# A change to a kernel

A Trainium2 kernel in raw Bass. Each change is traced through the code before it is run; then its result is given, and at the end why.

## The inputs

From the reference program:

~~~python
kernel_name = 'mk_adj_preln_d2_adj_256_64c5e9'
_drawn_inputs = setup_inputs
def setup_inputs(seed: int = 0):
    np.random.seed(seed)
    _w = jnp.asarray
    def _rec_inputs():
        import jax
        import jax.numpy as jnp
        _gk = jax.random.key(seed)
        x = -0.0002928 + 1 * jax.random.normal(jax.random.fold_in(_gk, 1), (8, 2048, 256), jnp.float32)
        _w = (1.0 + jnp.arange(2048, dtype=jnp.float32)) ** -0.5
        _w = _w / _w.mean()
        _pij = jnp.clip(0.00195312 * _w[:, None] * _w[None, :], 0.0, 1.0)
        _a = jax.random.uniform(jax.random.fold_in(_gk, 2), (8, 2048, 2048)) < _pij
        adj = _a.astype(jnp.int32)
        return x, adj
    x, adj = _rec_inputs()
    def _L0_gnn_setup():
        import jax, jax.numpy as jnp
        import numpy as np
        NEG_INF = -1000000000.0
        LEAKY_SLOPE = 0.2
        key = jax.random.key(seed)
        k1, k2, k3, k4, k5 = jax.random.split(key, 5)
        B, N, F_in, F_out = (8, 2048, 256, 256)
        x = jax.random.normal(k1, (B, N, F_in), dtype=jnp.float32)
        adj = jax.random.randint(k2, (B, N, N), 0, 2, dtype=jnp.int32)
        W = jax.random.normal(k3, (F_out, F_in), dtype=jnp.float32) * 0.05
        a_src = jax.random.normal(k4, (F_out,), dtype=jnp.float32) * 0.05
        a_dst = jax.random.normal(k5, (F_out,), dtype=jnp.float32) * 0.05
        return {'x': x, 'adj': adj, 'W': W, 'a_src': a_src, 'a_dst': a_dst}
    _L0_gnn_all = _L0_gnn_setup()
    _L0_gnn_in = {k: v for k, v in _L0_gnn_all.items() if k in ('W', 'a_src', 'a_dst', )}
    del _L0_gnn_all
    def _L1_gnn_setup():
        import jax, jax.numpy as jnp
        import numpy as np
        NEG_INF = -9000000000000000.0
        ALPHA = 0.2
        key = jax.random.key(seed)
        k1, k2, k3, k4 = jax.random.split(key, 4)
        B, N, C_IN, C_OUT, H = (8, 2048, 256, 256, 4)
        node_feats = jax.random.normal(k1, (B, N, C_IN), dtype=jnp.float32)
        adj_matrix = jax.random.randint(k2, (B, N, N), 0, 2, dtype=jnp.int32)
        eye = jnp.eye(N, dtype=jnp.int32)[None]
        adj_matrix = jnp.maximum(adj_matrix, eye)
        W = jax.random.normal(k3, (C_OUT, C_IN), dtype=jnp.float32) * (1.414 / np.sqrt(C_IN))
        b = jnp.zeros((C_OUT,), dtype=jnp.float32)
        a = jax.random.normal(k4, (H, 2 * (C_OUT // H)), dtype=jnp.float32) * 0.1
        return {'node_feats': node_feats, 'adj_matrix': adj_matrix, 'W': W, 'b': b, 'a': a}
    _L1_gnn_all = _L1_gnn_setup()
    _L1_gnn_in = {k: v for k, v in _L1_gnn_all.items() if k in ('W', 'b', 'a', )}
    del _L1_gnn_all
    return {
        "x": x,
        "adj": adj,
        "L0_gnn_W": _L0_gnn_in["W"],
        "L0_gnn_a_src": _L0_gnn_in["a_src"],
        "L0_gnn_a_dst": _L0_gnn_in["a_dst"],
        "L1_gnn_W": _L1_gnn_in["W"],
        "L1_gnn_b": _L1_gnn_in["b"],
        "L1_gnn_a": _L1_gnn_in["a"],
    }
def setup_inputs(seed=0):
    import zlib
    import numpy as np
    out = dict(_drawn_inputs(seed))
    spreads = {'L1_gnn_b': (0.0, 0.1)}
    factors = {}
    for name, (base, spread) in spreads.items():
        noise = np.random.default_rng([zlib.crc32(name.encode()), seed]).standard_normal(out[name].shape)
        drawn = base * np.exp(spread * noise) if base else spread * noise
        out[name] = jnp.asarray(drawn.astype(out[name].dtype))
    for name, factor in factors.items():
        out[name] = (out[name] * factor).astype(out[name].dtype)
    return out
~~~

## The kernel

This version passes the check below. Parts that the changes do not touch are left out, as marked.

~~~python
import concourse.bass as bass
from concourse import mybir
from contextlib import ExitStack
def gat_two_layers(nc: bass.Bass, x_in: bass.AP, adj: bass.AP, W0: bass.AP, a0_src: bass.AP, a0_dst: bass.AP,
                   W1: bass.AP, b1: bass.AP, a1: bass.AP, out: bass.AP):
    fp32, bf16, fp16 = mybir.dt.float32, mybir.dt.bfloat16, mybir.dt.float16
    u8, i8, u32, fp8 = mybir.dt.uint8, mybir.dt.int8, mybir.dt.uint32, mybir.dt.float8e4
    ALU, ACT, AX = mybir.AluOpType, mybir.ActivationFunctionType, mybir.AxisListType
    B, N, F = x_in.shape
    P = 128
    KC = F // P
    NJ = N // P
    CH = 4
    NC = NJ // CH
    CI = CH * P
    H = a1.shape[0]
    C = F // H
    E0 = F + 2
    EH = C + 2
    E1 = H * EH
    HEADS = (1, H)
    COLS = (E0, E1)
    RING = 4
    JG = 4
    G = NJ // JG
    HG = H * G
    BRING = 4
    CRING = 2
    AB_GROUPS = [0, 1]
    B_GROUPS = [0, 1, 4, 7, 10, 13]
    LEAD = 4
    CF = C + 1
    NS, NN = 3 * CF, 2 * CF
    ROWS = CH
    LOW = 2.0 ** 11
    LEAKY = 0.2
    EPS = 1e-5
    TINY = 1.2e-38
    CHUNKS = B * NC
    UNITS = P // NJ
    XSLOTS = 2 * NC
    MSLOTS = NC + 2
    def order(do_a, do_b, do_l):
        events = []
        for h in range(H):
            last = h == H - 1
            a = [("A", G * h + i) for i in range(G)] if do_a else [None] * G
            g = [("G", h, i) for i in range(G)] if do_b else [None] * G
            load = [("L", 2, h)] if do_l else []
            ea = [("EA",)] if do_a and last else []
            x1 = [("X1", 0)] if do_a and do_b and last else []
            eb = [("EB", h)] if do_b else []
            if not last:
                events += [a[0], a[1], g[0], g[1], a[2]] + load + [g[2], a[3], g[3]] + eb
            else:
                events += [a[0], a[1], a[2], a[3]] + ea + [g[0], g[1]] + load
                events += [g[2], g[3]] + x1 + eb
        return [e for e in events if e]
    def compared(kind):
        vec = {"A": [], "AB": AB_GROUPS, "B": B_GROUPS}[kind]
        return vec, [i for i in range(HG) if i not in vec]
    def vector_order(kind, events):
        work = [e for e in events if e[0] in ("A", "G", "X1")]
        own = compared(kind)[0]
        out_order = []
        for i, e in enumerate(work):
            nxt = work[i + 1] if i + 1 < len(work) else None
            if e[0] == "A":
                if nxt and nxt[0] == "G" and G * nxt[1] + nxt[2] not in own:
                    out_order += [("N", nxt[1], nxt[2]), e, ("S", nxt[1], nxt[2])]
                else:
                    out_order += [e]
            elif e[0] == "X1":
                out_order += [e]
            elif ("N", e[1], e[2]) not in out_order:
                out_order += [("C0", e[1], e[2])] if G * e[1] + e[2] in own else []
                out_order += [("N", e[1], e[2]), ("S", e[1], e[2])]
            if e[0] == "G" and e[1:] == (1, 0):
                out_order += [("MEAN",)]
        return out_order
    step_a = order(1, 0, 1)
    STEP_A_FIRST, STEP_A, STEP_A_END = step_a, step_a[:4] + [("X1", 1)] + step_a[4:], [("X1", 0)]
    STEP_AB, STEP_AB_NO_LOAD, STEP_B = order(1, 1, 1), order(1, 1, 0), order(0, 1, 0)
    NR = CRING
    ctx = ExitStack()
    with ctx:
        def sb(name, shape, dt=fp32):
            return ctx.enter_context(nc.sbuf_tensor(name, shape, dt))
        def pb(name, shape, dt=fp32):
            return ctx.enter_context(nc.psum_tensor(name, shape, dt))
        def sem(name):
            return ctx.enter_context(nc.semaphore(name))
        AT_TILES = max(BRING * 2 * JG * CI, NJ * E1 * 4)
        AT_C = AT_TILES + RING * CI * 4
        AT_NUMA = AT_C + CRING * JG * CI
        AT_NUMS = AT_NUMA + CH * (F + 1) * 4
        AT_NUMN = AT_NUMS + CH * NS * 4
        shared = sb("shared", [P, AT_NUMN + CH * NN * 4], u8)
        def part(at, size, dt):
            return shared[:, at:at + size].bitcast(dt)
        bits = part(0, BRING * 2 * JG * CI, fp8).rearrange("p (r t j i) -> p r t j i", r=BRING, t=2, j=JG // 2)
        tiles = part(AT_TILES, RING * CI * 4, fp32).rearrange("p (r i) -> p r i", r=RING)
        cmp = part(AT_C, CRING * JG * CI, i8).rearrange("p (r j i) -> p r j i", r=CRING, j=JG // 2)
        numA = part(AT_NUMA, CH * (F + 1) * 4, fp32).rearrange("p (k e) -> p k e", k=CH)
        numS = part(AT_NUMS, CH * NS * 4, fp32).rearrange("p (k e) -> p k e", k=CH)
        numN = part(AT_NUMN, CH * NN * 4, fp32).rearrange("p (k e) -> p k e", k=CH)
        S1 = part(0, NJ * E1 * 4, fp32).rearrange("p (j e) -> p j e", j=NJ)
        yT = part(AT_TILES, 2 * KC * CI * 4, fp32).rearrange("p (s k i) -> p s k i", s=2, k=KC)
        y = part(AT_C, 2 * CH * F * 4, fp32).rearrange("p (s k f) -> p s k f", s=2, k=CH)
        Wn = part(AT_TILES, 2 * KC * F * 4, fp32).rearrange("p (l k f) -> p l k f", l=2, k=KC)
        split = part(AT_NUMS, CH * H * CF * 4, fp32).rearrange("p (j e) -> p j e", e=CF)
        squares = part(AT_NUMS, KC * F * 4, fp32).rearrange("p (k f) -> p k f", k=KC)
        assert AT_C + 2 * CH * F * 4 <= AT_NUMS
        assert 2 * CI <= E1 * 4
        c0 = sb("c0", [P, JG // 2, 2 * CI], u8)
        mask = sb("mask", [P, MSLOTS, NJ // 2, 2 * CI], u8)
        xb = sb("xb", [P, XSLOTS, CH, F])
        S0 = sb("S0", [P, NJ, E0])
        Sw = sb("Sw", [P, NJ, H, 3, CF], bf16)
        Sv = sb("Sv", [P, NJ, H, 2, CF], fp16)
        Rb = sb("Rb", [P, H + 1, CI])
        adj_rows = sb("adj_rows", [P, ROWS, N], fp8)
        WT = [sb("WT0", [P, KC, E0]), sb("WT1", [P, KC, E1])]
        a_cols = sb("a_cols", [P, KC, 2 + 2 * H])
        b_col = sb("b_col", [P, KC])
        bias = sb("bias", [P, E1])
        ident = sb("ident", [P, P])
        mean_h = [sb("mean_h0", [P, E0]), sb("mean_h1", [P, E1])]
        ysum = sb("ysum", [P, 2, KC, NC])
        ysums = sb("ysums", [P, KC])
        stats = sb("stats", [P, 3, CH, 6])
        mv = sb("mv", [P, 3, CH, 2])
        var_eps = sb("var_eps", [P, 3, CH])
        neg_mean = sb("neg_mean", [P, 3, CH])
        half = sb("half", [P, CH])
        minus_half = sb("minus_half", [P, CH])
        minus_one = sb("minus_one", [P, CH])
        alone_now = sb("alone_now", [P, CH])
        rstd = sb("rstd", [P, 2, NC, CH])
        shift = sb("shift", [P, 2, NC, CH])
        w_norm = sb("w_norm", [P, KC])
        b_abs = sb("b_abs", [P, KC])
        f_bound = sb("f_bound", [P, KC])
        scale = sb("scale", [P, H])
        scale_inv = sb("scale_inv", [P, H])
        d_part = [sb("d_part0", [P, 1]), sb("d_part1", [P, H])]
        d_max = [sb("d_max0", [P, 1]), sb("d_max1", [P, H])]
        dd = [sb("dd0", [P, NJ, 1]), sb("dd1", [P, NJ, H])]
        ss = [sb("ss0", [P, NJ, 1]), sb("ss1", [P, NJ, H])]
        w = [sb("w0", [P, NJ, 1]), sb("w1", [P, NJ, H])]
        v = [sb("v0", [P, NJ, 1]), sb("v1", [P, NJ, H])]
        wv = sb("wv", [P, NJ, H])
        R = sb("R", [P, UNITS, NJ])
        R_rows = sb("R_rows", [UNITS * NJ, P])
        Rs = sb("Rs", [P, NJ, H])
        alone = sb("alone", [P, NC, CH])
        denA = sb("denA", [P, CH])
        denB = sb("denB", [P, CH])
        R_dram = nc.dram_tensor("R_dram", [B, UNITS, N], fp32, kind="Internal").ap()
        accA = pb("accA", [P, CH, 512])
        accB = pb("accB", [P, 3, 512])
        misc_ps = pb("misc_ps", [P, 512])
        S_AT = ((0, 0), (0, NS), (1, 0), (2, 0))
        N_AT = ((1, NS), (1, NS + NN), (2, NS), (2, NS + NN))
        def sums(kind, h):
            return accA if kind == "B" and h % 2 == 0 else accB
        names = """w_loaded consts prep_t prep_e bound setup x_loaded0 x_loaded1 x_loaded2 x_loaded3 adj0 adj1 adj2 adj3
            mask_in0 mask_in1 mask_in2 mask_in3
            stats_done0 stats_done1 mv_ready0 mv_ready1 ve_ready0 ve_ready1 rstd_ready0 rstd_ready1
            norm_ready0 norm_ready1 y_ready yt_turned yt_ready feat_done feat_moved0 feat_moved1
            chain exp_ready scaled hv_ready ones_ready s_made s_chain n_made n_high n_rest sw_ready sv_ready
            misc_done misc_used tile_ready tile_free c_ready c0_ready n_ready bits_ready bits_free
            a_moved a_den a_rec a_sum x1_ready mean_added b_moved b_sum b_den x2_ready
            out_done rows_out rb_in0 rb_in1 rb_in2 rb_in3 rb_in4 passed""".split()
        S = {n: sem(n) for n in names}
        x_loaded = [S[f"x_loaded{t}"] for t in range(NC)]
        adj_loaded = [S[f"adj{r}"] for r in range(ROWS)]
        mask_in = [S[f"mask_in{r}"] for r in range(ROWS)]
        rb_in = [S[f"rb_in{u}"] for u in range(H + 1)]
        def of_pair(w, first, count):
            return slice(2 * first + w, 2 * (first + count), 2)
        def heads_view(L, col):
            if L == 0:
                return S0[:, :, F + col:F + col + 1]
            return S1.rearrange("p j (h e) -> p j h e", h=H)[:, :, :, C + col]
        def layer_index(ph, L):
            return 2 * ph if L == 0 else 2 * ph - 1
        def compares_before(kind, n):
            if kind == "B":
                first = NC * (B - 1)
                return [len(ab) * first + len(b) * (n - (NC + first))
                        for ab, b in zip(compared("AB"), compared("B"))]
            return [len(ab) * (n - NC) for ab in compared("AB")]
        def misc_before_layer(kind, ph, L):
            if kind == "A":
                return 0
            return 6 * ph - 3 + (3 if L == 0 else 0)
        def compared_before(kind, n, h):
            own, theirs = [sum(i < G * h + G for i in part_) for part_ in compared(kind)[::-1]]
            before = compares_before(kind, n)
            return before[1] + own, before[0] + theirs
        def wait(eng, s, value):
            if not isinstance(value, int) or value > 0:
                eng.wait_ge(s, value)
        def wait_alone(eng, s, value):
            wait(eng, s, value)
            eng.sem_inc(S["passed"], 1)
        def phases_written_out(eng, features, steps, first_chunk):
            features("A", 0)
            first_chunk()
            steps("A", STEP_A_FIRST, 0, 0)
            for c in range(1, NC):
                steps("A", STEP_A, 0, c)
            steps("A", STEP_A_END, 0, NC - 1)
            for ph in range(1, B):
                features("AB", ph)
                for c in range(NC):
                    steps("AB", STEP_AB if ph < B - 1 or c < NC - 2 else STEP_AB_NO_LOAD, ph, c)
            features("B", B)
            for c in range(NC):
                steps("B", STEP_B, B, c)
        def phases(eng, features, steps, first_chunk=lambda: None):
            features("A", 0)
            first_chunk()
            steps("A", STEP_A_FIRST, 0, 0)
            with eng.Fori(1, NC) as c:
                steps("A", STEP_A, 0, c)
            steps("A", STEP_A_END, 0, NC - 1)
            with eng.Fori(1, B - 1) as ph:
                features("AB", ph)
                with eng.Fori(0, NC - 1) as c:
                    steps("AB", STEP_AB, ph, c)
                steps("AB", STEP_AB, ph, NC - 1)
            features("AB", B - 1)
            with eng.Fori(0, NC - 2) as c:
                steps("AB", STEP_AB, B - 1, c)
            steps("AB", STEP_AB_NO_LOAD, B - 1, NC - 2)
            steps("AB", STEP_AB_NO_LOAD, B - 1, NC - 1)
            features("B", B)
            with eng.Fori(0, NC) as c:
                steps("B", STEP_B, B, c)
        block = ctx.enter_context(nc.Block())
        @block.sync
        def _(sp):
            def load_x(m, t):
                return sp.dma_start(xb[:, m % XSLOTS, :, :].rearrange("p (t w) f -> p t (w f)", w=2),
                                    x_rows[m, :, :, :]).then_inc(x_loaded[t], 16)
            def turn_mask(q):
                for r in range(CH):
                    sp.wait_ge(adj_loaded[r], 16 * q + 16)
                    sp.dma_start_transpose(mask[:, q % MSLOTS, :, :].bitcast(bf16)[:, :, r * P:(r + 1) * P],
                                           adj_rows[:, r, :].bitcast(bf16)).then_inc(mask_in[r], 16)
            x_rows = x_in.rearrange("b (c t p w) f -> (b c) p t (w f)", t=CH // 2, p=P, w=2)
            out_rows = out.rearrange("b (c t p w) f -> (b c) p t (w f)", t=CH // 2, p=P, w=2)
            for L, Wd in enumerate((W0, W1)):
                sp.dma_start(Wn[:, L, :, :], Wd.rearrange("(k p) f -> p k f", p=P)).then_inc(S["w_loaded"], 16)
            sp.wait_ge(S["consts"], 1)
            with nc.allow_non_contiguous_dma("small vectors, once"):
                for col, a in enumerate((a0_dst, a0_src)):
                    sp.dma_start(a_cols[:, :, col], a.rearrange("(k p) -> p k", p=P)).then_inc(S["w_loaded"], 16)
                sp.dma_start(b_col[:, :], b1.rearrange("(k p) -> p k", p=P)).then_inc(S["w_loaded"], 16)
                for h in range(H):
                    p0, k = h * C % P, h * C // P
                    for which in range(2):
                        sp.dma_start(a_cols[p0:p0 + C, k, 2 + 2 * h + which],
                                     a1[h, (1 - which) * C:(2 - which) * C]).then_inc(S["w_loaded"], 16)
            sp.dma_start(bias[:, :].rearrange("p (h e) -> p h e", h=H)[:, :, 0:C],
                         b1.rearrange("(h c) -> h c", h=H).partition_broadcast(P)).then_inc(S["w_loaded"], 16)
            for m in range(XSLOTS):
                if m >= NC:
                    sp.wait_ge(x_loaded[m - NC], 16)
                load_x(m, m % NC)
            def store(m):
                sp.wait_ge(S["x2_ready"], H * m + (H + 1))
                sp.dma_start(out_rows[m, :, :, :],
                             xb[:, m % XSLOTS, :, :].rearrange("p (t w) f -> p t (w f)", w=2)).then_inc(S["out_done"], 16)
                sp.wait_ge(S["out_done"], 16 * m + 16)
            def store_rows(kind, ph, L):
                i, units = layer_index(ph, L), slice(H, H + 1) if L == 0 else slice(0, H)
                sp.wait_ge(S["misc_used"], misc_before_layer(kind, ph, L) + 3)
                sp.dma_start(R_dram[ph - L, units, :].rearrange("u (j p) -> (u j) p", p=P),
                             R_rows[units.start * NJ:units.stop * NJ, :]).then_inc(S["rows_out"], 16)
                sp.wait_ge(S["rows_out"], 16 * i + 16)
            def load_rb(b, c, u):
                sp.dma_start(Rb[:, u, :], R_dram[b, u, c * CI:(c + 1) * CI].partition_broadcast(P)).then_inc(rb_in[u], 16)
            def step(kind, ph, c):
                n = NC * ph + c
                if kind != "A" and c + 1 < NC:
                    for h in range(H):
                        on_act, on_dve = compared_before(kind, n, h)
                        sp.wait_ge(S["c_ready"], on_act)
                        sp.wait_ge(S["c0_ready"], on_dve)
                        load_rb(ph - 1, c + 1, h)
                        if h == H - 2 and kind != "B":
                            sp.wait_ge(S["tile_ready"], NJ * n + NJ)
                            load_rb(ph, c + 1, H)
                elif c + 1 < NC:
                    sp.wait_ge(S["tile_ready"], NJ * n + NJ)
                    load_rb(ph, c + 1, H)
                m = n - NC
                if kind != "A":
                    store(m)
                    if m + XSLOTS < CHUNKS:
                        load_x(m + XSLOTS, c)
                if m + MSLOTS < CHUNKS:
                    turn_mask(m + MSLOTS)
            turn_mask(0)
            for ph in range(B + 1):
                kind = "A" if ph == 0 else "AB" if ph < B else "B"
                if kind != "A":
                    store_rows(kind, ph, 1)
                    for h in range(H):
                        load_rb(ph - 1, 0, h)
                if kind != "B":
                    store_rows(kind, ph, 0)
                    load_rb(ph, 0, H)
                if kind == "A":
                    turn_mask(1)
                for c in range(NC):
                    step(kind, ph, c)
        @block.gpsimd
        def _(pool):
            adj_view = adj.rearrange("b (q t p w) n -> (b q) t w p n", t=CH // 2, p=P, w=2)
            def load_adj(q, r):
                wait(pool, mask_in[r], 16 * q)
                pool.dma_start(adj_rows[:, r, :], adj_view[q, r // 2, r % 2, :, :]).then_inc(adj_loaded[r], 16)
            pool.sem_inc(S["x1_ready"], 1)
            pool.sem_inc(S["norm_ready1"], 1)
            pool.sem_inc(S["x2_ready"], 1)
            pool.memset(a_cols[:, :, :], 0.0).then_inc(S["consts"], 1)
            for r in range(ROWS):
                load_adj(0, r)
            pool.memset(half[:, :], 0.5)
            pool.memset(minus_half[:, :], -0.5)
            pool.memset(minus_one[:, :], -1.0)
            pool.memset(R[:, :, :], 0.0)
            pool.memset(ident[:, :], 0.0).then_inc(S["consts"], 1)
            pool.wait_ge(S["consts"], 2)
            pool.affine_select(out=ident[:, :], in_=ident[:, :], compare_op=ALU.not_equal, fill=1.0, base=0,
                               pattern=[[-1, P]], channel_multiplier=1).then_inc(S["consts"], 1)
            pool.wait_ge(S["bound"], 1)
            pool.tensor_tensor(w_norm[:, :], w_norm[:, :], half[:, 0:KC], ALU.pow).then_inc(S["bound"], 1)
            pool.wait_ge(S["bound"], 4)
            pool.tensor_tensor(scale[:, :], scale_inv[:, :], minus_one[:, 0:H], ALU.pow).then_inc(S["bound"], 1)
            def norm(L, n, slot, place):
                mv_ready, ve_ready = S[f"mv_ready{L}"], S[f"ve_ready{L}"]
                rstd_ready, norm_ready = S[f"rstd_ready{L}"], S[f"norm_ready{L}"]
                if L == 0:
                    wait_alone(pool, norm_ready, n - 1)
                wait_alone(pool, mv_ready, n + 1)
                pool.tensor_scalar(var_eps[:, slot, :], mv[:, slot, :, 1], EPS, None, ALU.add)
                pool.tensor_scalar(neg_mean[:, slot, :], mv[:, slot, :, 0], -1.0, None, ALU.mult)\
                    .then_inc(ve_ready, 1)
                pool.wait_ge(ve_ready, n + 1)
                pool.tensor_tensor(rstd[:, L, place, :], var_eps[:, slot, :], minus_half[:, :], ALU.pow)\
                    .then_inc(rstd_ready, 1)
                pool.wait_ge(rstd_ready, n + 1)
                pool.tensor_tensor(shift[:, L, place, :], rstd[:, L, place, :], neg_mean[:, slot, :], ALU.mult)\
                    .then_inc(norm_ready, 1)
            def features(kind, ph):
                if kind == "A":
                    for t in range(NC):
                        norm(0, t, t % 2, t)
                    return
                if kind == "AB":
                    for t in range(NC):
                        norm(0, NC * ph + t, t % 2, t)
                wait_alone(pool, S["exp_ready"], 4 * ph)
                pool.tensor_tensor(v[1][:, :, :], v[1][:, :, :],
                                   scale[:, :].unsqueeze(1).to_broadcast([P, NJ, H]), ALU.mult)
                pool.tensor_tensor(Rs[:, :, :], R[:, 0:H, :].rearrange("p u j -> p j u"),
                                   scale_inv[:, :].unsqueeze(1).to_broadcast([P, NJ, H]), ALU.mult)\
                    .then_inc(S["scaled"], 1)
                wait_alone(pool, S["scaled"], ph)
                def raw_of(t):
                    return S1[:, CH * t:CH * t + CH, :].rearrange("p j (h e) -> p (j h) e", h=H)[:, :, 0:CF]
                def rest(t):
                    high = Sv[:, CH * t:CH * t + CH, :, 0, :].rearrange("p j h e -> p (j h) e")
                    wait_alone(pool, S["n_high"], NC * (ph - 1) + (t + 1))
                    pool.tensor_tensor(raw_of(t), raw_of(t), high, ALU.subtract).then_inc(S["n_rest"], 1)
                for t in range(NC):
                    wait_alone(pool, S["s_made"], NC * (ph - 1) + (t + 1))
                    vs = v[1][:, CH * t:CH * t + CH, :].rearrange("p j h -> p (j h)").unsqueeze(2)
                    pool.tensor_tensor(raw_of(t), raw_of(t), vs.to_broadcast([P, CH * H, CF]), ALU.mult)\
                        .then_inc(S["n_made"], 1)
                    if t:
                        rest(t - 1)
                rest(NC - 1)
            def steps(kind, events, ph, c):
                n = ph * NC + c
                for e in events:
                    if e[0] == "X1":
                        norm(1, n - e[1], 2, c - e[1])
                    elif e[0] == "EB":
                        h = e[1]
                        g = H * (n - NC) + h
                        xs = xb[:, (n + NC) % XSLOTS, :, h * C:(h + 1) * C]
                        ns, nn = numS[:, :, 0:CF], numN[:, :, 0:CF]
                        def done(i):
                            wait_alone(pool, S["b_sum"], 6 * g + (i + 1))
                        wait_alone(pool, S["b_moved"], g + 2)
                        if h == 0:
                            wait_alone(pool, S["mean_added"], n - (NC - 1))
                        low = numN[:, :, CF:2 * CF]
                        pool.tensor_scalar(low, low, 1 / LOW, None, ALU.mult)
                        pool.tensor_tensor(ns, ns, numS[:, :, CF:2 * CF], ALU.add).then_inc(S["b_sum"], 1)
                        done(0)
                        pool.tensor_tensor(nn, nn, low, ALU.add)
                        pool.tensor_tensor(ns, ns, numS[:, :, 2 * CF:3 * CF], ALU.add).then_inc(S["b_sum"], 1)
                        done(1)
                        r_rows = Rs[:, :, :].rearrange("p (c k) h -> p c k h", k=CH)[:, c, :, h:h + 1]
                        pool.tensor_tensor(nn, nn, r_rows.to_broadcast([P, CH, CF]), ALU.mult)\
                            .then_inc(S["b_sum"], 1)
                        done(2)
                        pool.tensor_tensor(ns, ns, nn, ALU.add).then_inc(S["b_sum"], 1)
                        done(3)
                        pool.tensor_scalar(denB[:, :], ns[:, :, C], TINY, None, ALU.max).then_inc(S["b_sum"], 1)
                        done(4)
                        pool.tensor_tensor(denB[:, :], denB[:, :], minus_one[:, :], ALU.pow)\
                            .then_inc(S["b_sum"], 1)
                        done(5)
                        pool.tensor_tensor(ns[:, :, 0:C], ns[:, :, 0:C],
                                           denB[:, :].unsqueeze(2).to_broadcast([P, CH, C]), ALU.mult)\
                            .then_inc(S["b_den"], 1)
                        wait_alone(pool, S["b_den"], g + 1)
                        pool.tensor_tensor(xs, xs, ns[:, :, 0:C], ALU.add).then_inc(S["x2_ready"], 1)
                    elif e[0] == "L":
                        load_adj(n + e[1], e[2])
            def first_chunk():
                for r in range(ROWS):
                    load_adj(1, r)
            phases_written_out(pool, features, steps, first_chunk)
        @block.scalar
        def _(act):
            act.sem_inc(S["a_moved"], 1)
            act.sem_inc(S["b_moved"], 1)
            for L in range(2):
                for k in range(KC):
                    i = 2 * (KC * L + k)
                    act.wait_ge(S["prep_t"], i + 1)
                    src = accA[:, 0, 0:F]
                    if L == 0:
                        nc.scalar.activation(WT[0][:, k, 0:F], src, ACT.Copy).then_inc(S["prep_e"], 1)
                    else:
                        nc.scalar.activation(WT[1][:, k, :].rearrange("p (h e) -> p h e", h=H)[:, :, 0:C],
                                             src.rearrange("p (h c) -> p h c", h=H), ACT.Copy)\
                            .then_inc(S["prep_e"], 1)
                    act.wait_ge(S["prep_t"], i + 2)
                    if L == 0:
                        nc.scalar.activation(WT[0][:, k, F:F + 2], accA[:, 1, 0:2], ACT.Copy)\
                            .then_inc(S["prep_e"], 1)
                    else:
                        nc.scalar.activation(WT[1][:, k, :].rearrange("p (h e) -> p h e", h=H)[:, :, C:C + 2],
                                             accA[:, 1, 0:2 * H].rearrange("p (h e) -> p h e", h=H), ACT.Copy)\
                            .then_inc(S["prep_e"], 1)
            act.wait_ge(S["prep_t"], 4 * KC + 1)
            nc.scalar.activation(bias[:, :].rearrange("p (h e) -> p h e", h=H)[:, :, C:C + 2],
                                 accA[:, 2, 0:2 * H].rearrange("p (h e) -> p h e", h=H), ACT.Copy)\
                .then_inc(S["prep_e"], 1)
            def move_rows(kind, ph, L):
                i = layer_index(ph, L)
                act.wait_ge(S["misc_done"], misc_before_layer(kind, ph, L) + 3)
                wait(act, S["rows_out"], 16 * i)
                nc.scalar.activation(R_rows[:, :], misc_ps[:, 0:P], ACT.Copy).then_inc(S["misc_used"], 1)
            def norm(ph, L, t, ks=range(CH)):
                f, s = NC * layer_index(ph, L) + t, t % 2
                wait(act, S["yt_turned"], f - 1)
                wait_alone(act, S[f"norm_ready{L}"], NC * (ph - L) + (t + 1 + L))
                for k in ks:
                    nc.scalar.activation(y[:, s, k, :], xb[:, (NC * (ph - L) + t) % XSLOTS, k, :], ACT.Relu,
                                         bias=shift[:, L, t, k:k + 1], scale=rstd[:, L, t, k:k + 1])\
                        .then_inc(S["y_ready"], 1)
            def features(kind, ph):
                def move_yt(L, t):
                    f, s = NC * layer_index(ph, L) + t, t % 2
                    act.wait_ge(S["yt_turned"], f + 1)
                    wait(act, S["feat_done"], CH * (f - 1))
                    for k in range(KC):
                        nc.scalar.activation(yT[:, s, k, :], accA[:, k, :], ACT.Copy,
                                             accum_out=ysum[:, L, k, t:t + 1]).then_inc(S["yt_ready"], 1)
                def move_features(t, ks):
                    for k in ks:
                        act.wait_ge(S["feat_done"], CH * (NC * layer_index(ph, 0) + t) + (k + 1))
                        nc.scalar.activation(S0[:, CH * t + k, :], accA[:, 2 + k % 2, 0:E0], ACT.Copy)\
                            .then_inc(S["feat_moved0"], 1)
                def exps(L):
                    i = layer_index(ph, L)
                    act.wait_ge(S["chain"], 4 * i + 4)
                    nc.scalar.activation(v[L][:, :, :], dd[L][:, :, :], ACT.Exp, scale=LEAKY)\
                        .then_inc(S["exp_ready"], 1)
                    if L == 1:
                        nc.scalar.activation(wv[:, :, :], dd[1][:, :, :], ACT.Exp)
                    nc.scalar.activation(w[L][:, :, :], dd[L][:, :, :], ACT.Exp, scale=1 - LEAKY)
                    units = slice(H, H + 1) if L == 0 else slice(0, H)
                    nc.scalar.activation(R[:, units, :].rearrange("p u j -> p j u"), ss[L][:, :, :], ACT.Exp,
                                         scale=-(1 - LEAKY)).then_inc(S["exp_ready"], 1)
                    act.wait_ge(S["exp_ready"], 2 * i + 2)
                def scale_features(t):
                    for j in range(CH * t, CH * t + CH):
                        nc.scalar.activation(S0[:, j, 0:F], S0[:, j, 0:F], ACT.Copy, scale=v[0][:, j, :])
                    js = slice(CH * t, CH * t + CH)
                    nc.scalar.activation(S0[:, js, F:F + 1], v[0][:, js, :], ACT.Copy).then_inc(S["hv_ready"], 1)
                def low(t):
                    act.wait_ge(S["n_rest"], NC * (ph - 1) + (t + 1))
                    nc.scalar.activation(Sv[:, CH * t:CH * t + CH, :, 1, :].rearrange("p j h e -> p (j h) e"),
                                         S1[:, CH * t:CH * t + CH, :]
                                         .rearrange("p j (h e) -> p (j h) e", h=H)[:, :, 0:CF],
                                         ACT.Copy, scale=LOW).then_inc(S["sv_ready"], 1)
                if kind != "A":
                    move_yt(1, 0)
                    wait(act, S["x1_ready"], NC * ph + 1)
                    norm(ph, 1, 1)
                    for t in range(1, NC):
                        move_yt(1, t)
                        if t + 1 < NC:
                            norm(ph, 1, t + 1)
                        elif kind == "AB":
                            norm(ph, 0, 0)
                if kind == "A":
                    norm(ph, 0, 0)
                if kind == "B":
# ... lines 522 to 555 left out
                def compare(i):
                    h, g, place = i // G, i % G, mine.index(i)
                    slot = place % CRING
                    if first_of[h] == i:
                        act.wait_ge(rb_in[h], 16 * (n - NC) + 16)
                    used = mine[place - CRING] if place >= CRING else mine[place - CRING] - HG
                    act.wait_ge(S["n_ready"], HG * (n - NC) + (NR + used + 1))
                    for jj in range(JG):
                        last = nc.scalar.activation(cmp[:, slot, jj // 2, of_pair(jj % 2, 0, CI)], Rb[:, h, :], ACT.Sign,
                                                    bias=w[1][:, JG * g + jj, h:h + 1], scale=-1.0)
                    last.then_inc(S["c_ready"], 1)
# ... lines 567 to 603 left out
        def _(pe):
            pe.wait_ge(S["consts"], 3)
            pe.wait_ge(S["w_loaded"], 16 * (6 + 2 * H))
            for L in range(2):
                acols = a_cols[:, :, 0:2] if L == 0 else a_cols[:, :, 2:2 + 2 * H]
                na = 2 * HEADS[L]
                for k in range(KC):
                    i = 2 * (KC * L + k)
                    wait(pe, S["prep_e"], i)
                    for o in range(KC):
                        last = nc.tensor.transpose(accA[:, 0, o * P:(o + 1) * P],
                                                   Wn[:, L, o, k * P:(k + 1) * P], ident[:, :])
                    last.then_inc(S["prep_t"], 1)
                    for o in range(KC):
                        last = nc.tensor.matmul(accA[:, 1, 0:na], Wn[:, L, o, k * P:(k + 1) * P],
                                                acols[:, o, :], start=o == 0, stop=o == KC - 1)
                    last.then_inc(S["prep_t"], 1)
            for o in range(KC):
                last = nc.tensor.matmul(accA[:, 2, 0:2 * H], b_col[:, o:o + 1].to_broadcast([P, P]),
                                        a_cols[:, o, 2:2 + 2 * H], start=o == 0, stop=o == KC - 1)
            last.then_inc(S["prep_t"], 1)
            pe.wait_ge(S["bound"], 3)
            for o in range(KC):
                last = nc.tensor.transpose(accA[:, 3, o * P:(o + 1) * P],
                                           f_bound[:, o:o + 1].to_broadcast([P, P]), ident[:, :])
            last.then_inc(S["prep_t"], 1)
            pe.wait_ge(S["prep_e"], 4 * KC + 1)
            def features(kind, ph):
                def turn_y(L, t):
                    f, s = NC * layer_index(ph, L) + t, t % 2
                    wait(pe, S["yt_ready"], 2 * f)
                    for k in range(CH):
                        pe.wait_ge(S["y_ready"], CH * f + (k + 1))
                        for kc in range(KC):
                            last = nc.tensor.transpose(accA[:, kc, k * P:(k + 1) * P],
                                                       y[:, s, k, kc * P:(kc + 1) * P], ident[:, :])
                    last.then_inc(S["yt_turned"], 1)
                def feats(L, t):
                    f, s = NC * layer_index(ph, L) + t, t % 2
                    pe.wait_ge(S["yt_ready"], 2 * f + 2)
                    for k in range(CH):
                        if L == 0 and kind == "AB" and CH * t + k < 2:
                            pe.wait_ge(S["feat_moved1"], CH * NC * ph + (k - 1))
                        elif CH * t + k >= 2:
                            pe.wait_ge(S[f"feat_moved{L}"], CH * NC * (ph - L) + (CH * t + k - 1))
                        for kc in range(KC):
                            last = nc.tensor.matmul(accA[:, 2 + k % 2, 0:COLS[L]], yT[:, s, kc, k * P:(k + 1) * P],
                                                    WT[L][:, kc, :], start=kc == 0, stop=kc == KC - 1)
                        last.then_inc(S["feat_done"], 1)
                def turn_max(L):
                    i, m = layer_index(ph, L), misc_before_layer(kind, ph, L)
                    pe.wait_ge(S["chain"], 4 * i + 1)
                    wait(pe, S["misc_used"], m)
                    for h in range(HEADS[L]):
                        last = nc.tensor.transpose(misc_ps[:, h * P:(h + 1) * P],
                                                   d_part[L][:, h:h + 1].to_broadcast([P, P]), ident[:, :])
                    last.then_inc(S["misc_done"], 1)
                def mean(L):
                    i, m = layer_index(ph, L), misc_before_layer(kind, ph, L)
                    pe.wait_ge(S["chain"], 4 * i + 2)
                    pe.wait_ge(S["misc_used"], m + 1)
                    for kc in range(KC):
                        last = nc.tensor.matmul(misc_ps[:, 0:COLS[L]], ysums[:, kc:kc + 1].to_broadcast([P, P]),
                                                WT[L][:, kc, :], start=kc == 0, stop=kc == KC - 1)
                    last.then_inc(S["misc_done"], 1)
                def turn_rows(L):
                    pe.wait_ge(S["exp_ready"], 2 * layer_index(ph, L) + 2)
                    pe.wait_ge(S["misc_used"], misc_before_layer(kind, ph, L) + 2)
                    nc.tensor.transpose(misc_ps[:, 0:P], R[:, :, :].rearrange("p u j -> p (u j)"), ident[:, :])\
                        .then_inc(S["misc_done"], 1)
# ... lines 674 to 743 left out
        def _(dve):
            dve.sem_inc(S["tile_free"], RING)
            dve.sem_inc(S["bits_free"], BRING)
            dve.sem_inc(S["n_ready"], NR)
            dve.wait_ge(S["w_loaded"], 16 * (6 + 2 * H))
            nc.vector.tensor_tensor(squares, Wn[:, 1, :, :], Wn[:, 1, :, :], ALU.mult).then_inc(S["setup"], 1)
            nc.vector.scalar_tensor_tensor(out=b_abs[:, :], in0=b_col[:, :], scalar=-1.0, in1=b_col[:, :],
                                           op0=ALU.mult, op1=ALU.max).then_inc(S["setup"], 1)
            dve.wait_ge(S["setup"], 2)
            nc.vector.tensor_reduce(w_norm[:, :], squares, AX.X, ALU.add).then_inc(S["bound"], 1)
            dve.wait_ge(S["bound"], 2)
            nc.vector.scalar_tensor_tensor(out=f_bound[:, :], in0=w_norm[:, :], scalar=float(F) ** 0.5,
                                           in1=b_abs[:, :], op0=ALU.mult, op1=ALU.add).then_inc(S["bound"], 1)
            dve.wait_ge(S["prep_t"], 4 * KC + 2)
            nc.vector.tensor_reduce(scale_inv[:, :], accA[:, 3, 0:F].rearrange("p (h c) -> p h c", h=H),
                                    AX.X, ALU.max).then_inc(S["setup"], 1)
            dve.wait_ge(S["setup"], 3)
            nc.vector.tensor_scalar(scale_inv[:, :], scale_inv[:, :], 1.0, 2.0 ** -14, ALU.max, ALU.mult)\
                .then_inc(S["bound"], 1)
            def mean_variance(L, n, slot, used):
                wait_alone(dve, S[f"norm_ready{L}"], used)
                for k in range(CH):
                    last = nc.vector.bn_stats(stats[:, slot, k, :], xb[:, n % XSLOTS, k, :])
                last.then_inc(S[f"stats_done{L}"], 1)
                wait_alone(dve, S[f"stats_done{L}"], n + 1)
                for k in range(CH):
                    last = nc.vector.bn_aggr(mv[:, slot, k, :], stats[:, slot, k, :])
                last.then_inc(S[f"mv_ready{L}"], 1)
            def features(kind, ph):
                def statistics0(t):
                    dve.wait_ge(x_loaded[t], 16 * ph + 16)
                    mean_variance(0, NC * ph + t, t % 2, NC * ph + t - 1)
                def move_features(t):
                    for k in range(CH):
                        g = CH * (NC * layer_index(ph, 1) + t) + k
                        dve.wait_ge(S["feat_done"], g + 1)
                        nc.vector.tensor_tensor(S1[:, CH * t + k, :], accA[:, 2 + k % 2, 0:E1], bias[:, :], ALU.add)\
                            .then_inc(S["feat_moved1"], 1)
                def maxima(L):
                    first = NC * layer_index(ph, L)
                    dve.wait_ge(S[f"feat_moved{L}"], CH * NC * (ph - L + 1))
                    nc.vector.tensor_reduce(d_part[L][:, :], heads_view(L, 0).rearrange("p j h -> p h j"),
                                            AX.X, ALU.max).then_inc(S["chain"], 1)
                    dve.wait_ge(S["yt_ready"], 2 * (first + NC))
                    if L == 0 and kind == "AB":
                        dve.wait_ge(S["misc_done"], misc_before_layer(kind, ph, 1) + 2)
                    nc.vector.tensor_reduce(ysums[:, :], ysum[:, L, :, :], AX.X, ALU.add).then_inc(S["chain"], 1)
# ... lines 791 to 804 left out
                def mean(L):
                    m = misc_before_layer(kind, ph, L)
                    dve.wait_ge(S["misc_done"], m + 2)
                    if L == 0:
                        nc.vector.tensor_scalar(mean_h[0][:, :], misc_ps[:, 0:E0], 1.0 / N, None, ALU.mult)\
                            .then_inc(S["misc_used"], 1)
                    else:
                        nc.vector.scalar_tensor_tensor(out=mean_h[1][:, :], in0=misc_ps[:, 0:E1], scalar=1.0 / N,
                                                       in1=bias[:, :], op0=ALU.mult, op1=ALU.add)\
                            .then_inc(S["misc_used"], 1)
# ... lines 815 to 840 left out
                def high(t):
                    dve.wait_ge(S["n_made"], NC * (ph - 1) + (t + 1))
                    nc.vector.tensor_copy(Sv[:, CH * t:CH * t + CH, :, 0, :].rearrange("p j h e -> p (j h) e"),
                                          S1[:, CH * t:CH * t + CH, :]
                                          .rearrange("p j (h e) -> p (j h) e", h=H)[:, :, 0:CF])\
                        .then_inc(S["n_high"], 1)
# ... lines 847 to 882 left out
            def steps(kind, events, ph, c):
# ... lines 884 to 886 left out
                for e in vector_order(kind, events):
                    if e[0] == "A":
                        j = e[1]
                        if j == 0:
                            dve.wait_ge(rb_in[H], 16 * n + 16)
                            for r in range(ROWS):
                                dve.wait_ge(mask_in[r], 16 * n + 16)
                        if j % 2 == 0:
                            dve.wait_ge(S["tile_free"], NJ * n + (j + 2))
# ... lines 896 to 964 left out
def kernel(x, adj, L0_gnn_W, L0_gnn_a_src, L0_gnn_a_dst, L1_gnn_W, L1_gnn_b, L1_gnn_a):
# ... lines 966 to 968 left out
    nc = bacc.Bacc("TRN2", target_bir_lowering=False, num_devices=1)
    given = dict(x=x, adj=adj, W0=L0_gnn_W, a0_src=L0_gnn_a_src, a0_dst=L0_gnn_a_dst,
                 W1=L1_gnn_W, b1=L1_gnn_b, a1=L1_gnn_a)
    arrays = {f"in_{name}": np.ascontiguousarray(a) for name, a in given.items()}
    args = [nc.dram_tensor(name, a.shape, mybir.dt.from_np(a.dtype), kind="ExternalInput").ap()
            for name, a in arrays.items()]
    out = nc.dram_tensor("out", arrays["in_x"].shape, mybir.dt.float32, kind="ExternalOutput").ap()
# ... lines 976 to 978 left out
~~~

## The check

Each version is built for the chip and then run in the instruction-level simulator with its race detector on. The run must end, and the outputs must be finite and agree with the reference within bounds. A version can fail by a data race, a semaphore race, a deadlock, NaN or inf, wrong values, a read of memory that it has not written, or a refusal by the build. The simulator fills memory that was never written with NaN and refuses most reads of bytes that still belong to an earlier tile. The race detector takes semaphore waits and drains, with what follows from them, as order. Queue order serves between TensorE's matmuls and transposes, except in the row-tile case below; on another engine it does not order a compute instruction's write after an earlier compute instruction's read, whatever the distance. It also counts as data races, when nothing orders them, two engines on one PSUM bank and 32-partition quadrant, reads included; two matmuls from different row tiles of one tiling mode into one bank and quadrant; and two Pool instructions in which different Q7 cores both read or both write the same 16 partitions, the cores being counted from each operand's start partition. A wait on an engine's compute instruction covers its earlier compute instructions. Most reads of SBUF or PSUM bytes last written under another tensor's name are refused, padding included.

## Change 1, to the kernel above

~~~diff
--- before.py
+++ after.py
@@ -119,7 +119,6 @@
         Sw = sb("Sw", [P, NJ, H, 3, CF], bf16)
         Sv = sb("Sv", [P, NJ, H, 2, CF], fp16)
         Rb = sb("Rb", [P, H + 1, CI])
-        adj_rows = sb("adj_rows", [P, ROWS, N], fp8)
         WT = [sb("WT0", [P, KC, E0]), sb("WT1", [P, KC, E1])]
         a_cols = sb("a_cols", [P, KC, 2 + 2 * H])
         b_col = sb("b_col", [P, KC])
@@ -156,6 +155,7 @@
         alone = sb("alone", [P, NC, CH])
         denA = sb("denA", [P, CH])
         denB = sb("denB", [P, CH])
+        adj_bytes = nc.dram_tensor("adj_bytes", [CHUNKS, CH, P, N], fp8, kind="Internal").ap()
         R_dram = nc.dram_tensor("R_dram", [B, UNITS, N], fp32, kind="Internal").ap()
         accA = pb("accA", [P, CH, 512])
         accB = pb("accB", [P, 3, 512])
@@ -249,7 +249,7 @@
                 for r in range(CH):
                     sp.wait_ge(adj_loaded[r], 16 * q + 16)
                     sp.dma_start_transpose(mask[:, q % MSLOTS, :, :].bitcast(bf16)[:, :, r * P:(r + 1) * P],
-                                           adj_rows[:, r, :].bitcast(bf16)).then_inc(mask_in[r], 16)
+                                           adj_bytes[q, r, :, :].bitcast(bf16)).then_inc(mask_in[r], 16)
             x_rows = x_in.rearrange("b (c t p w) f -> (b c) p t (w f)", t=CH // 2, p=P, w=2)
             out_rows = out.rearrange("b (c t p w) f -> (b c) p t (w f)", t=CH // 2, p=P, w=2)
             for L, Wd in enumerate((W0, W1)):
@@ -323,7 +323,7 @@
             adj_view = adj.rearrange("b (q t p w) n -> (b q) t w p n", t=CH // 2, p=P, w=2)
             def load_adj(q, r):
                 wait(pool, mask_in[r], 16 * q)
-                pool.dma_start(adj_rows[:, r, :], adj_view[q, r // 2, r % 2, :, :]).then_inc(adj_loaded[r], 16)
+                pool.dma_start(adj_bytes[q, r, :, :], adj_view[q, r // 2, r % 2, :, :]).then_inc(adj_loaded[r], 16)
             pool.sem_inc(S["x1_ready"], 1)
             pool.sem_inc(S["norm_ready1"], 1)
             pool.sem_inc(S["x2_ready"], 1)
~~~

### Trace

1. The hunks in order.
 - Hunk 1 drops the SBUF tensor `adj_rows`, [128, 4, 2048] fp8, 8192 bytes a partition.
 - Hunk 2 adds the DRAM tensor `adj_bytes`, [CHUNKS, CH, P, N] = [32, 4, 128, 2048] fp8, kind Internal.
 - Hunk 3 makes the transposing DMA on SP read `adj_bytes[q, r, :, :].bitcast(bf16)`, indexed by chunk q and row block r, signalling `mask_in[r]`.
 - Hunk 4 makes the casting DMA on Pool write `adj_bytes[q, r, :, :]`, signalling `adj_loaded[r]`. No count or wait changes.

2. Space and leftover names. SBUF only shrinks. DRAM grows by 32·4·128·2048 = 33,554,432 bytes, small beside the 24 GiB of HBM. Both printed uses of `adj_rows`, in `turn_mask` and `load_adj`, are converted. Parts of the ACT, PE and DVE code are left out; no printed line there names the tensor.

3. Is the new write legal? `adj_view[q, r // 2, r % 2, :, :]` is [p = 128, n = 2048] int32, with p stepping two rows and n contiguous. The destination is [128, 2048] fp8, so the shapes agree. A cast from int32 needs a DMA issued from GpSimd, as the Trainium skill's page on DMA bandwidth and descriptors states; the line is `pool.dma_start`. Neither side is PSUM. Rows are contiguous on both sides, so no element-sized run appears.

4. Is the new read legal? The block is [128, 2048] bytes, viewed as [128, 1024] in bf16, with an even byte offset and a contiguous last dimension. The same skill page asks of a transpose: issued from SP or ACT, destination in SBUF, 2-byte dtype, partition dimension a multiple of 16, 32-byte alignment. SP issues it; the destination is `mask`; 128 rows suffice; each r starts at column r·128 of bf16, 256 bytes apart. That page's fallback for DRAM inputs below 16 rows or 128 columns does not apply. A DRAM source is therefore within the stated rules.

5. Does the transposed shape still match? The destination `mask[:, q % 6, :, :].bitcast(bf16)[:, :, r * P:(r + 1) * P]` is [128, 8, 128], since 2·CI = 1024 bytes are 512 bf16. The source remains 128 rows by 1024 columns: eight blocks of 128 columns onto 128 partitions. The logical matrix is the same as the one held in SBUF. The Trainium skill does not say how the builder arranges a three-dimensional output for a DRAM source in particular, so a little uncertainty stays on this operand.

6. Does every q index exist, and is each block written before it is read? Pool's `load_adj(0, r)` runs at setup, and `first_chunk` loads q = 1. Step n then loads n + 2 from event ("L", 2, h), with h giving r = 0..3. First trip n = 0 loads q = 2; a middle one, n = 13, loads 15. The last step with loads is ph 7, c = 1, n = 29, loading q = 31, because `c < NC - 2` selects STEP_AB_NO_LOAD for c = 2, 3. So q covers 0..31, the size of the first dimension. `phases_written_out` and SP's `range` loops keep q a Python integer.

7. On SP, `turn_mask(0)` and `turn_mask(1)` come first. Step m = n − 4 then turns q = n + 2 while it is below 32, ending at 31. For q = 0, `wait_ge(adj_loaded[r], 16)` needs the first load complete; for q = 15 it needs 256; for q = 31, 512. Could 16q + 16 be reached by mixed increments of two loads? `wait(pool, mask_in[r], 16 * q)` holds load q until transpose q − 1 finished, and that transpose followed load q − 1's full count. One load per r is in flight, so the value is unambiguous.

8. Could a DRAM write meet a read? Each (q, r) block is written once and read once, and the full semaphore stands between them, which the skill says means all data landed. Reuse of storage has disappeared, so the old write-after-read wait on `mask_in` is merely stronger than required. The writer and reader share the name `adj_bytes`.

9. Could the waits now cycle? Transpose q needs load q; load q needs transpose q − 1. At q = 0 `wait` skips zero, so the chain starts. SP issues `turn_mask(1)` only after `store_rows` and `load_rb`, in its original place. Crossbar transposes still come from SP alone, so no second transposing stream exists. The `mask` slot reuse waits are untouched.

10. Values: 0/1 integers become the same fp8 bytes, and the pairing into bf16 keeps the same byte order. The riskiest access is the transpose out of DRAM; `sp.wait_ge(adj_loaded[r], 16 * q + 16)` orders it, and its operands meet the listed constraints. The remaining doubt is a builder rule on this source form. The forecast is a pass.

Verdict before the run: it passes the check (chance of passing: 83 in 100).

### Result

The version passed the check. It also gave the right result on a Trainium2 chip.

## Why change 1 passed

A near version failed with a semaphore race:

~~~text
SemaphoreRace: SP (I-102) increments semaphore 118:mask_in0 from 32 to 48 and is not ordered after Pool (I-953)'s wait for it >= 32, which can be met by SP (I-92) (incremented it to 32) and also by this update: on hardware the wait may pass after either.
~~~

From that version to this one:

~~~diff
--- before.py
+++ after.py
@@ -165,5 +165,5 @@
         def sums(kind, h):
             return accA if kind == "B" and h % 2 == 0 else accB
-        names = """w_loaded consts prep_t prep_e bound setup x_loaded0 x_loaded1 x_loaded2 x_loaded3 adj0 adj1 adj2 adj3 adj4 adj5 adj6 adj7
+        names = """w_loaded consts prep_t prep_e bound setup x_loaded0 x_loaded1 x_loaded2 x_loaded3 adj0 adj1 adj2 adj3
             mask_in0 mask_in1 mask_in2 mask_in3
             stats_done0 stats_done1 mv_ready0 mv_ready1 ve_ready0 ve_ready1 rstd_ready0 rstd_ready1
@@ -175,5 +175,5 @@
         S = {n: sem(n) for n in names}
         x_loaded = [S[f"x_loaded{t}"] for t in range(NC)]
-        adj_loaded = [S[f"adj{r}"] for r in range(2 * ROWS)]
+        adj_loaded = [S[f"adj{r}"] for r in range(ROWS)]
         mask_in = [S[f"mask_in{r}"] for r in range(ROWS)]
         rb_in = [S[f"rb_in{u}"] for u in range(H + 1)]
@@ -248,5 +248,5 @@
             def turn_mask(q):
                 for r in range(CH):
-                    sp.wait_ge(adj_loaded[q % 2 * ROWS + r], 16 * (q // 2) + 16)
+                    sp.wait_ge(adj_loaded[r], 16 * q + 16)
                     sp.dma_start_transpose(mask[:, q % MSLOTS, :, :].bitcast(bf16)[:, :, r * P:(r + 1) * P],
                                            adj_bytes[q, r, :, :].bitcast(bf16)).then_inc(mask_in[r], 16)
@@ -323,7 +323,6 @@
             adj_view = adj.rearrange("b (q t p w) n -> (b q) t w p n", t=CH // 2, p=P, w=2)
             def load_adj(q, r):
-                wait(pool, mask_in[r], 16 * (q - 1))
-                pool.dma_start(adj_bytes[q, r, :, :], adj_view[q, r // 2, r % 2, :, :])\
-                    .then_inc(adj_loaded[q % 2 * ROWS + r], 16)
+                wait(pool, mask_in[r], 16 * q)
+                pool.dma_start(adj_bytes[q, r, :, :], adj_view[q, r // 2, r % 2, :, :]).then_inc(adj_loaded[r], 16)
             pool.sem_inc(S["x1_ready"], 1)
             pool.sem_inc(S["norm_ready1"], 1)
~~~

The place most easily broken is the handshake between Pool's casting load and SP's transpose once `adj_rows` is gone. Each `(q, r)` block of `adj_bytes` is written once, so the buffer no longer needs the wait on `mask_in[r]`; the semaphore counts still rely on it. `wait(pool, mask_in[r], 16 * q)` keeps one load per `r` in flight: load q starts after transpose q − 1 completed, and that transpose followed `sp.wait_ge(adj_loaded[r], 16 * q + 16)` for q − 1. So each value of `adj_loaded[r]` comes from one load, and `mask_in[r]` cannot pass 16q before Pool's wait for 16q is over, because transpose q needs the load behind that wait.

The near version waited for `16 * (q - 1)` and split `adj_loaded` by parity of q. Its message shows SP raising `mask_in0` from 32 to 48, unordered after Pool's wait for >= 32. Under that code `16 * (q - 1)` is 32 at q = 3, so this is load 3's wait; the increment to 48 belongs to transpose 2, which of the loads needs only those up to load 2. Nothing made transpose 2's increment follow load 3's wait, or transpose 1's increment to 32. The deciding rule, that a wait must not be meetable by a later unordered increment, comes from the message.

The trace in hindsight. Steps 7 and 9 decided it: step 7 tied load q to transpose q − 1 and found one load per `r` in flight; step 9 showed that the chain starts at q = 0.

Recounted: 32·4·128·2048 = 33,554,432 bytes; the thresholds for q = 0, 15 and 31 are 16, 256 and 512; step n = 29 loads q = 31.

Step 8 called the old wait "merely stronger than required", which holds for the bytes it discusses; the near version shows that the same wait also orders the semaphore's increments.

The doubt in steps 5 and 10 about a three-dimensional transpose output from a DRAM source is settled by the passing run and the right result on the chip. Step 2 named the left-out lines.

To carry over. When a staging buffer gets a fresh block per trip, so that a reuse wait no longer protects its bytes, check whether that wait still keeps the semaphore counts unambiguous: a later increment of a semaphore that could meet an earlier `>=` wait on it in place of the increments which that wait counted must be ordered after that wait, or after those increments.
